# A change to a kernel

A Trainium2 kernel in raw Bass for eight cores. Each change is traced through the code before it is run; then its result is given, and at the end why.

## The inputs

From the reference program:

~~~python
kernel_name = 'mk_seq_preln_d1_jaxref_1024_ed2715'
def setup_inputs(seed: int = 0):
    np.random.seed(seed)
    _w = jnp.asarray
    def _L0_attn_setup():
        import jax, jax.numpy as jnp
        import numpy as np
        B, S, E, H = (2, 2048, 1024, 16)
        D = E // H
        key = jax.random.key(seed)
        ks = jax.random.split(key, 8)
        hidden_states = jax.random.normal(ks[0], (B, S, E), dtype=jnp.float32)
        Wq = jax.random.normal(ks[1], (E, E), dtype=jnp.float32) * 0.02
        Wk = jax.random.normal(ks[2], (E, E), dtype=jnp.float32) * 0.02
        Wv = jax.random.normal(ks[3], (E, E), dtype=jnp.float32) * 0.02
        bq = jnp.zeros((E,), jnp.float32)
        bk = jnp.zeros((E,), jnp.float32)
        bv = jnp.zeros((E,), jnp.float32)
        eye = jnp.eye(E, dtype=jnp.float32)
        Wfq = eye + jax.random.normal(ks[4], (E, E), dtype=jnp.float32) * 0.02
        Wfk = eye + jax.random.normal(ks[5], (E, E), dtype=jnp.float32) * 0.02
        bfq = jnp.zeros((E,), jnp.float32)
        bfk = jnp.zeros((E,), jnp.float32)
        return dict(hidden_states=hidden_states, Wq=Wq, bq=bq, Wk=Wk, bk=bk, Wv=Wv, bv=bv, Wfq=Wfq, bfq=bfq, Wfk=Wfk, bfk=bfk)
    _L0_attn_in = _L0_attn_setup()
    def _L0_ffn_setup():
        import jax, jax.numpy as jnp
        import numpy as np
        HIDDEN = 1024
        INNER = 4096
        def _weight_quant(w):
            scale = 1.0 / jnp.clip(jnp.mean(jnp.abs(w)), 1e-05)
            wq = jnp.clip(jnp.round(w * scale), -1.0, 1.0) / scale
            return w + jax.lax.stop_gradient(wq - w)
        def _act_quant(x):
            scale = 127.0 / jnp.clip(jnp.max(jnp.abs(x), axis=-1, keepdims=True), 1e-05)
            xq = jnp.clip(jnp.round(x * scale), -128.0, 127.0) / scale
            return x + jax.lax.stop_gradient(xq - x)
        def _bitlinear(x, w):
            return jnp.einsum('bsi,oi->bso', _act_quant(x), _weight_quant(w))
        key = jax.random.key(seed)
        k0, k1, k2, k3 = jax.random.split(key, 4)
        x = jax.random.normal(k0, (4, 2048, HIDDEN), dtype=jnp.float32)
        w_gate = jax.random.normal(k1, (INNER, HIDDEN), dtype=jnp.float32) / np.sqrt(HIDDEN)
        w_up = jax.random.normal(k2, (INNER, HIDDEN), dtype=jnp.float32) / np.sqrt(HIDDEN)
        w_down = jax.random.normal(k3, (HIDDEN, INNER), dtype=jnp.float32) / np.sqrt(INNER)
        return {'x': x, 'w_gate': w_gate, 'w_up': w_up, 'w_down': w_down}
    _L0_ffn_in = _L0_ffn_setup()
    _d = {
        "L0_attn_hidden_states": _L0_attn_in["hidden_states"],
        "L0_attn_Wq": _L0_attn_in["Wq"],
        "L0_attn_bq": _L0_attn_in["bq"],
        "L0_attn_Wk": _L0_attn_in["Wk"],
        "L0_attn_bk": _L0_attn_in["bk"],
        "L0_attn_Wv": _L0_attn_in["Wv"],
        "L0_attn_bv": _L0_attn_in["bv"],
        "L0_attn_Wfq": _L0_attn_in["Wfq"],
        "L0_attn_bfq": _L0_attn_in["bfq"],
        "L0_attn_Wfk": _L0_attn_in["Wfk"],
        "L0_attn_bfk": _L0_attn_in["bfk"],
        "L0_ffn_w_gate": _L0_ffn_in["w_gate"],
        "L0_ffn_w_up": _L0_ffn_in["w_up"],
        "L0_ffn_w_down": _L0_ffn_in["w_down"],
    }
    _x0 = _d["L0_attn_hidden_states"]
    _d["L0_attn_hidden_states"] = jax.random.normal(jax.random.fold_in(jax.random.key(seed), 1), (4, 4096, 1024), dtype=_x0.dtype)
    del _x0
    return _d
~~~

## The kernel

This version passes the check below. Parts that the changes do not touch are left out, as marked.

~~~python
import numpy as np
import ml_dtypes
import concourse.bass as bass
import concourse.mybir as mybir
from concourse.bass_utils import run_bass_kernel_spmd
from contextlib import ExitStack
F32 = mybir.dt.float32
F16 = mybir.dt.float16
BF16 = mybir.dt.bfloat16
I32 = mybir.dt.int32
F8 = mybir.dt.float8e4
AX = mybir.AxisListType.X
ALU = mybir.AluOpType
ACTF = mybir.ActivationFunctionType
bfd = ml_dtypes.bfloat16
D = 1024
CH = D // 128
DI = 4096
# ... lines 19 to 21 left out
TQ = 16
TKV = 32
NQ = TQ * 128
ROUND32 = 12582912.0
ROUND16 = 1536.0
DEFER = 5
NWST = 4
NWF = 3
LAG = 3
NXF = 6
class Token:
    def __init__(self, name):
        self.name = name
        self.sem = None
        self.val = None
class Program:
    COUNT = {"tensor": "cPE", "vector": "cDV", "scalar": "cAC",
# ... lines 39 to 44 left out
    def at(self, *name):
        if name not in self.tokens:
            self.tokens[name] = Token(name)
        return self.tokens[name]
    def put(self, eng, fn, after=(), done=None, sem=None):
        by = 16 if sem else 1
        sem = sem or (self.COUNT[eng] if done else None)
        if sem:
            self.count[sem] = self.count.get(sem, 0) + by
        if done:
            tok = self.at(*done)
            assert tok.val is None, done
            tok.sem, tok.val = sem, self.count[sem]
        self.lists[eng].append((fn, tuple(a for a in after if a), sem, by))
    def run(self, eng, e, sems):
        seen = {}
        for fn, after, sem, by in self.lists[eng]:
            need = {}
            for tok in after:
                assert tok.val is not None, tok.name
                if tok.val > seen.get(tok.sem, 0):
                    need[tok.sem] = max(need.get(tok.sem, 0), tok.val)
            seen.update(need)
            need = list(need.items())
# ... lines 69 to 71 left out
            if need:
                inst.wait_op(sems[need[-1][0]], need[-1][1], "sem-ge")
            if sem:
                inst.then_inc(sems[sem], by)
def build_nc():
    nc = bass.Bass("TRN2", target_bir_lowering=False,
                   dynamic_dma_scratch_size=1024)
    P = Program()
    at = P.at
    def ext(name, shape, dt=F32):
        return nc.dram_tensor(name, shape, dt, kind="ExternalInput")
    x_own, x_oth = ext("x_own", [NQ, D]), ext("x_oth", [NQ, D])
    w_in = {n: ext(n, [D, D]) for n in ("wk", "wfkT", "wvT", "wq", "wfqT")}
    bk8, bq8 = ext("bk8", [128, CH]), ext("bq8", [128, CH])
    b_in = {n: ext(n, [D]) for n in ("bfk", "bfq", "bv")}
    wg_in, wu_in = ext("wgT", [D, DI]), ext("wuT", [D, DI])
# ... lines 88 to 94 stand in the diff
        assert top[0] <= 229344, top[0]
        return top[0] - size
    def sb(name, n, dt, off):
        return nc.alloc_sbuf_tensor_at(name, [128, n], dt, offset=off)
    rSM = region(4096)
    rWG, rWU, rWC = region(32768), region(32768), region(32768)
    rWV, rXR, rLG = region(16384), region(16384), region(8192)
    rXT, rXH, rVS = region(16384), region(6144), region(4160)
    rBB, rKV, rTM = region(8192), region(2112), region(4096)
    rBV, rEL, rWS = region(4096), region(2048), region(8192 * NWST)
    rHQ = region(4096)
    identb = sb("identb", 128, BF16, rSM)
    identh = sb("identh", 128, F16, rSM + 256)
    ones = sb("ones", 128, F32, rSM + 512)
    b8 = sb("b8", 2 * CH, F32, rSM + 1024)
    cst = sb("cst", 8, F32, rSM + 1088)
    absc = sb("absc", 48, F32, rSM + 1152)
    msum = sb("msum", 16, F32, rSM + 1344)
# ... lines 113 to 119 stand in the diff
    rden = sb("rden", 16, F32, rSM + 1792)
    bn2 = sb("bn2", 12, F32, rSM + 1856)
    mv2 = sb("mv2", 2, F32, rSM + 1920)
    l2 = sb("l2", 16, F32, rSM + 1952)
    hmx = sb("hmx", 8, F32, rSM + 2016)
    hsc = sb("hsc", 32, F32, rSM + 2176)
    nw = sb("nw", 2, F32, rSM + 2112)
    lnv = sb("lnv", 4, F32, rSM + 2144)
    wnat = sb("wnat", CH * D, BF16, rWG)
    wfT = sb("wfT", CH * D, BF16, rWG + 16384)
    wg8 = sb("wg8", CH * DI, F8, rWG)
    stage = sb("stage", 8 * D, F32, rWU)
    wu8 = sb("wu8", CH * DI, F8, rWU)
    wcq = sb("wcq", CH * D, BF16, rWC)
    wck = sb("wck", CH * D, BF16, rWC + 16384)
    wd8 = sb("wd8", 32 * D, F8, rWC)
    wv = sb("wv", CH * D, BF16, rWV)
# ... lines 137 to 146 stand in the diff
    hqTb = sb("hqTb", DI, BF16, rBB)
    hqTc = sb("hqTc", 2 * D, BF16, rXT + 12288)
    hqTd = sb("hqTd", 2 * D, BF16, rHQ)
# ... lines 150 to 154 left out
    eld = [sb("eld0", D, BF16, rEL), sb("eld1", D, BF16, rVS)]
    bkc = sb("bkc", D, F32, rBB)
    bqc = sb("bqc", D, F32, rBB + 4096)
# ... lines 158 to 162 left out
    def hqT_at(t, c):
        if t % 3 < 2:
            b = (hqTa, hqTb)[t % 3]
        else:
            b, c = (hqTc, hqTd)[c // 16], c % 16
        return b, c * 128
# ... lines 169 to 175 left out
    ps = st.enter_context(nc.psum_tensor("ps", [128, 4096], F32))
# ... lines 177 to 179 left out
    T = ps[:, 2048:2560]
    Tb, Th = T.bitcast(BF16), T.bitcast(F16)
    KB = [ps[:, 2560:3072], ps[:, 3072:3584], ps[:, 3584:4096]]
    def pe(fn, after=(), done=None):
        P.put("tensor", fn, after, done)
    def dv(fn, after=(), done=None):
        P.put("vector", fn, after, done)
    def ac(fn, after=(), done=None):
        P.put("scalar", fn, after, done)
    def gp(fn, after=(), done=None):
# ... lines 190 to 195 stand in the diff
    chunks += [("wfkT", j, 512, 512, wfT) for j in range(CH)]
    chunks += [("wvT", j, 0, D, wv) for j in range(CH)]
# ... lines 198 to 203 left out
    def load_chunk(n):
        name, j, o, k, _ = chunks[n]
        sp(f"dS{n % 8}", stage[:, (n % 8) * D:(n % 8) * D + k],
# ... lines 207 to 210 left out
    def cast_chunk(n, engs="va"):
# ... lines 212 to 216 left out
        after = [at("chunk", n)]
        if n >= NV:
            after.append(at("BK"))
        if on_dve(n):
            dv(lambda e: e.tensor_copy(o_, i_), after, ("cast", n))
        else:
            ac(lambda e: e.activation(o_, i_, ACTF.Copy, bias=0.0, scale=1.0),
               after, ("cast", n))
# ... lines 225 to 233 left out
    units = [(1, w, u) for w in range(2) for u in range(16)]
# ... lines 235 to 237 left out
    units += own
    NA = len(units)
    units += [(1, 2, u) for u in range(8, 16)] + [(2, 2, u) for u in range(16)]
    unit_id = {k: n for n, k in enumerate(units)}
    wslot_of = [n % NWST if n < NA else (n - NA) % NWF
                for n in range(len(units))]
    before = {}
    for n, s in enumerate(wslot_of):
        earlier = [m for m in range(n) if wslot_of[m] == s]
        before[n] = at("unit", earlier[-1]) if earlier else None
    last_x = max(m for m in range(len(units)) if wslot_of[m] == NWST - 1)
# ... lines 249 to 251 left out
    def unit_load(n):
        ps_, w, u = units[n]
        dst = wslot(n)
        if w == 2:
            dst = dst.rearrange("p (c i) -> p c i", i=D)
        sp(f"dW{wslot_of[n]}", dst, unit_src(w, u), [before[n]], ("wld", n))
    def unit_gp(n):
        ps_, w, u = units[n]
        if ps_ == 2:
            b = wslot(n)
            gp(lambda e: e.tensor_scalar(
                b, b, msum[:, 4 + w:5 + w], ROUND32, op0=ALU.mult,
                op1=ALU.add), [at("wld", n), at("scale", w)], ("usc", n))
    def unit_ac(n):
        ps_, w, u = units[n]
        b = wslot(n)
        if ps_ == 1:
            k = 16 * w + u
            ac(lambda e: e.activation(
                b, b, ACTF.Abs, bias=0.0, scale=1.0,
                accum_out=absc[:, k:k + 1]), [at("wld", n)], ("unit", n))
        else:
            o = unit_dst(w, u)
            after = [at("usc", n)]
            if w == 0 and u == 0:
                after += [at("CQ", 8)]
            if w == 1 and u == 0:
                after += [at("cast", len(chunks) - 1),
                          at("cast", len(chunks) - 2)]
            if w == 2 and u == 0:
                after += [at("Q", TQ - 1)]
            ac(lambda e: e.activation(
                o, b, ACTF.Sign, bias=cst[:, 1:2], scale=1.0,
                saturate=False), after, ("unit", n))
    def mean_dv1(w):
        dv(lambda e: e.reduce_sum(msum[:, w:w + 1],
                                  absc[:, 16 * w:16 * w + 16], axis=AX),
           [at("unit", unit_id[1, w, 15])], ("msum", w))
    def mean_pe(w, tfree):
        pe(lambda e: e.matmul(T[:, 0:1], ones[...], msum[:, w:w + 1],
                              start=True, stop=True),
           [at("msum", w), tfree], ("MN", w))
    def mean_dv2(w):
        dv(lambda e: e.tensor_scalar(
            msum[:, 12 + w:13 + w], T[:, 0:1], 1.0 / (D * DI), EPS,
            op0=ALU.mult, op1=ALU.max), [at("MN", w)], ("mean", w))
        dv(lambda e: e.reciprocal(msum[:, 4 + w:5 + w],
                                  msum[:, 12 + w:13 + w]),
           [at("mean", w)], ("scale", w))
        f = 1.0 / 127.0 if w < 2 else 1.0
        dv(lambda e: e.tensor_scalar(
            msum[:, 8 + w:9 + w], msum[:, 12 + w:13 + w], f, None,
            op0=ALU.mult), [at("mean", w)], ("deq", w))
    slot_units = {}
    n0 = 0
    for i in range(TKV):
        left, slots = (32 - n0, TQ - i) if i < TQ else (NA - n0, TKV - i)
# ... lines 309 to 318 stand in the diff
        t, src = (i, x_oth) if i < TQ else (i - TQ, x_own)
        return src.ap()[t * 128:(t + 1) * 128, :]
    slot_q = {i: i - TQ for i in range(TQ, TKV - DEFER)}
    late_q = list(range(TQ - DEFER, TQ))
    cq_slot = {4 + m: m for m in range(9)}
    item_no = [0]
# ... lines 325 to 332 stand in the diff
            for c in range(CH):
                l_, r_ = lhs(c), rhs(c, h)
                pe(lambda e, h=h, c=c, l_=l_, r_=r_: e.matmul(
                    AB[b][:, 512 * h:512 * h + 512], l_, r_,
                    start=(c == 0), stop=(c == CH - 1)),
                   (list(after) + [bank_free[b], also_free[b]])
                   if h == 0 and c == 0 else (),
                   done if h == 1 and c == CH - 1 else None)
        bank_free[b] = freed
# ... lines 342 to 359 left out
    item("BK", brep_lhs(0), w_rhs(wfT), [at("brep", 0)], ("BK",), at("BKe"))
    t_free = [at("CKe", 4, 1)]
    def pe_xt(i):
        for c in range(CH):
            pe(lambda e, c=c: e.transpose(
                Tb[:, c * 128:(c + 1) * 128], xh[:, c * 128:(c + 1) * 128],
                identb[...]),
# ... lines 367 to 380 stand in the diff
            o = KB[pr // 3][:, PSTR * (pr % 3):PSTR * (pr % 3) + 129]
            pe(lambda e, pr=pr, o=o: e.matmul(
# ... lines 383 to 385 left out
                stop=(i == TKV - 1 and pr in (2, 5, 7))),
# ... lines 387 to 389 left out
    def pe_k(i):
        item(("K", i), x_lhs(i), w_rhs(wck),
             [at("XTe", i), at("CKe", 7, 1), at("CKe", 6, 1)],
             ("K", i), at("TK", i))
# ... lines 394 to 402 stand in the diff
                                           c * D + m * 128 + 128],
                 w_rhs(wfT), [cast_of("wq", 7), cast_of("wfqT", 7)],
                 ("CQ", m), at("CQe", m))
        else:
            item(("CQ", 8), brep_lhs(1), w_rhs(wfT), [at("brep", 1)],
                 ("CQ", 8), at("CQe", 8))
    pe_xt(0)
    pe_k(0)
    pe_xt(1)
# ... lines 412 to 419 stand in the diff
            pe_cq(cq_slot[i])
        if i in mean_at:
            mean_pe(mean_at[i], t_free[0])
            t_free[0] = at("mean", mean_at[i])
        if i == TKV - 1:
            pe_q(late_q[0])
        elif i:
            pe_k(i + 1)
        pe_kv(i)
# ... lines 429 to 435 stand in the diff
            pe(lambda e, k=k, pr=pr: e.matmul(
                bank[:, PSTR * k:PSTR * k + PSTR],
                eld[t % 2][:, pr * 128:pr * 128 + 128],
                kvs[:, pr * PSTR:pr * PSTR + PSTR],
                start=(k == 0), stop=(pr in (2, 5, 7))),
               [at("eld", t), at("kvs", 0), at("kvs", 2), free]
               if k == 0 else (),
               ("ctx", t, part) if pr in (2, 5, 7) else None)
    def pe_at(t):
        for c in range(CH):
            pe(lambda e, c=c: e.transpose(
                Th[:, c * 128:(c + 1) * 128], aq16[:, c * 128:(c + 1) * 128],
                identh[...]),
# ... lines 449 to 463 stand in the diff
            pe(lambda e, c=c, b=b, o=o: e.matmul(
# ... lines 465 to 484 stand in the diff
            pe(lambda e, c=c: e.matmul(
                out, a[:, c * 128:c * 128 + 128],
                w8[:, c * DI + 512 * oc:c * DI + 512 * oc + 512],
# ... lines 488 to 520 stand in the diff
        s = i % 4
        sp(f"dX{s}", xr[:, s * D:(s + 1) * D], xsrc(i),
           [at("XH", i - 4) if i >= 4 else None], ("x", i))
    def load_bias(n, dst, done):
        sp("dC1", dst[...], b_in[n].ap().rearrange("(a d) -> a d", a=1)
           .broadcast_to([128, D]), (), done)
    for n in range(8):
        load_chunk(n)
    sp("dC2", b8[:, 0:CH], bk8.ap())
    sp("dC2", b8[:, CH:2 * CH], bq8.ap(), (), ("b8",))
    for n in range(8, NK):
        load_chunk(n)
    sp("dC0", identb[...], id_b.ap())
    sp("dC0", identh[...], id_h.ap(), (), ("ids",))
    load_x(0)
    load_bias("bfk", bkc, None)
# ... lines 537 to 540 left out
    for n in range(NK + 4, NV):
        load_chunk(n)
# ... lines 543 to 551 stand in the diff
                load_chunk(n)
        if i + 4 < TKV:
# ... lines 554 to 566 stand in the diff
        elif t < NXF:
            free = at("unit", last_x)
        else:
            free = at("yst", t - NXF)
        s = t % NXF
        sp(f"dX{s}" if s < 4 else f"dF{s}", xf(t), xsrc(TQ + t), [free],
           ("x2in", t))
# ... lines 574 to 596 stand in the diff
            load_xf(t + 3)
    for t in range(TQ - LAG, TQ):
        store_y(t)
    P.put("sync", lambda e: e.nop(),
          [at("yst", t) for t in range(TQ - NXF, TQ)])
# ... lines 602 to 611 left out
    def ac_r(i):
        s = i % 4
        ac(lambda e: e.activation(
            lnv[:, s:s + 1], mv[:, 2 * s + 1:2 * s + 2], ACTF.Ln,
            bias=cst[:, 0:1], scale=1.0), [at("mv", i), at("memset")],
           ("lnv", i))
        ac(lambda e: e.activation(
            rr[:, s:s + 1], lnv[:, s:s + 1], ACTF.Exp, bias=0.0,
            scale=-0.5), [at("lnv", i)], ("r", i))
# ... lines 621 to 625 left out
           [at("r", i), at("XT", i - 1) if i else None], ("XH", i))
    def dv_xte(i):
# ... lines 628 to 662 stand in the diff
           [at("EK", i)], ("rz", i))
    def dv_cqe(m):
        b = AB[item_bank[("CQ", m)]]
        if m < 8:
            dv(lambda e: e.tensor_copy(wcq[:, m * D:(m + 1) * D], b),
               [at("CQ", m)], ("CQe", m))
        else:
            dv(lambda e: e.tensor_tensor(bqc[...], bqc[...], b, op=ALU.add),
               [at("CQ", m), at("biases")], ("CQe", m))
# ... lines 672 to 676 left out
    def cke(mi, h):
# ... lines 678 to 682 left out
        else:
            ac(lambda e: e.activation(o, b, ACTF.Copy, bias=0.0, scale=1.0),
# ... lines 685 to 707 left out
    dv(lambda e: e.tensor_tensor(bkc[...], bkc[...], AB[item_bank["BK"]],
                                 op=ALU.add),
# ... lines 710 to 720 left out
        cast_chunk(n)
    for i in range(TKV):
# ... lines 723 to 730 stand in the diff
        if i + 3 < TKV:
            dv_stats(i + 3)
        if i in mean_at:
            mean_dv1(mean_at[i])
# ... lines 735 to 740 stand in the diff
            dv_tk(i + 1)
        if i + 2 < TKV:
            dv_xte(i + 2)
    dv_tq(late_q[0])
    def kvs_evac(put, name):
        banks = (0,) if name == 0 else (1, 2)
        for b in banks:
            npr = 3 if b < 2 else 2
            pv = KB[b][:, 0:npr * PSTR].rearrange("p (c k) -> p c k", k=PSTR)
            kv = kvs[:, 3 * b * PSTR:(3 * b + npr) * PSTR].rearrange(
                "p (c k) -> p c k", k=PSTR)
            for h in range(2):
                p0 = 64 * h
                put(kv[p0:p0 + 64, :, p0:p0 + 64],
                    pv[p0:p0 + 64, :, p0:p0 + 64], None)
                put(kv[p0:p0 + 64, :, 128 + h:129 + h],
                    pv[p0:p0 + 64, :, 128:129],
# ... lines 758 to 763 stand in the diff
        r = rden[:, 6 * part:6 * part + 2 * npr]
        pv = bank[:, 0:npr * PSTR].rearrange("p (c k) -> p c k", k=PSTR)
        o = tmp[:, 384 * part:384 * part + npr * 128]
        x2 = xf(t, 384 * part, 384 * part + npr * 128)
        dv(lambda e: e.reciprocal(
            r.rearrange("p (c k) -> p c k", k=2), pv[:, :, 128:130]),
           [at("ctx", t, part)], ("rden", t, part))
        dv(lambda e: e.tensor_tensor(
            o.rearrange("p (c h k) -> p c h k", h=2, k=64),
            pv[:, :, 0:128].rearrange("p c (h k) -> p c h k", k=64),
            r.rearrange("p (c h k) -> p c h k", h=2, k=1)
            .broadcast_to([128, npr, 2, 64]), op=ALU.mult),
           [at("rden", t, part)], ("cm", t, part))
        dv(lambda e: e.tensor_tensor(x2, x2, o, op=ALU.add),
           [at("cm", t, part), at("xb", t)], ("x2", t, part))
    def rsqrt(y, t):
        v, q = nw[:, 0:1], nw[:, 1:2]
        dv(lambda e: e.tensor_scalar(v, mv2[:, 1:2], EPS, None, op0=ALU.add),
# ... lines 782 to 785 left out
        dv(lambda e: e.tensor_scalar(
            y.bitcast(I32), q.bitcast(I32), -1.0, float(0x5f3759df),
            op0=ALU.mult, op1=ALU.add), [at("nw", t, 1)], ("nw", t, 2))
        for k in range(3):
# ... lines 790 to 792 left out
            dv(lambda e: e.tensor_scalar(
                q, q, -0.5, 1.5, op0=ALU.mult, op1=ALU.add),
               [at("nw", t, 3 * k + 3)], ("nw", t, 3 * k + 4))
# ... lines 796 to 804 stand in the diff
                bn2[:, 6 * h:6 * h + 6], x2[:, 512 * h:512 * h + 512]),
               xall, ("bn2", t, h))
        dv(lambda e: e.bn_aggr(mv2[...], bn2[...]),
           [at("bn2", t, 0), at("bn2", t, 1)], ("mv2", t))
# ... lines 809 to 816 stand in the diff
        dv(lambda e: e.tensor_scalar(
            l2[:, s + 2:s + 3], l2[:, s + 1:s + 2], l2[:, s:s + 1], EPS,
            op0=ALU.mult, op1=ALU.max), [at("mx2", t), at("r2", t)],
           ("mxr", t))
        dv(lambda e: e.reciprocal(l2[:, s + 3:s + 4], l2[:, s + 2:s + 3]),
           [at("mxr", t)], ("imx", t))
        dv(lambda e: e.tensor_scalar(
            l2[:, s + 4:s + 5], l2[:, s + 3:s + 4], l2[:, s:s + 1], 127.0,
            op0=ALU.mult, op1=ALU.mult), [at("imx", t)], ("f2", t))
        for k in range(2):
            dv(lambda e, k=k: e.tensor_scalar(
                l2[:, s + 5 + k:s + 6 + k], l2[:, s + 2:s + 3],
                msum[:, 8 + k:9 + k], None, op0=ALU.mult),
               [at("mxr", t), at("deq", k)], ("sgu", t, k))
    def ac_aq(t):
        s = 8 * (t % 2)
        ac(lambda e: e.activation(
            aq16[...], tmp[...], ACTF.Copy, bias=ROUND16,
            scale=l2[:, s + 4:s + 5]),
           [at("f2", t), at("AT", t - 1) if t else None], ("aq16", t))
    def dv_aqt(t):
        s = t % 2
        dv(lambda e: e.tensor_scalar(
            aqT[:, s * D:(s + 1) * D], Th, -ROUND16, None, op0=ALU.add),
# ... lines 841 to 853 stand in the diff
            d = 8 * (t % 4)
            dv(lambda e: e.tensor_scalar(
                hsc[:, d + 3:d + 4], hsc[:, d + 1:d + 2], msum[:, 10:11],
                None, op0=ALU.mult), [at("hc", t), at("deq", 2)],
               ("dsc", t))
        dv(lambda e: e.scalar_tensor_tensor(
            x2, KB[1 + h], hsc[:, 8 * (t % 4) + 3:8 * (t % 4) + 4], x2,
            op0=ALU.mult, op1=ALU.add),
           [at("down", t, h), at("dsc", t)], ("y", t, h))
    def dv_h(t, oc):
        s, s2, k = 8 * (t % 2), 4 * (t % 2), oc // 2
        sl = silu[:, (oc % 2) * 512:(oc % 2) * 512 + 512]
        dv(lambda e: e.scalar_tensor_tensor(
            hmid[:, 512 * oc:512 * oc + 512], U[oc % 2], l2[:, s + 6:s + 7],
            sl, op0=ALU.mult, op1=ALU.mult),
           [at("U", t, oc), at("silu", t, oc), at("sgu", t, 1),
            at("hq", t - 1, k) if t else None], ("h", t, oc))
# ... lines 871 to 875 left out
    def dv_hscale(t):
# ... lines 877 to 882 left out
            op0=ALU.max, op1=ALU.mult), [at("hm", t)], ("hc", t))
# ... lines 884 to 912 stand in the diff
            bias=nm[:, i % 2:i % 2 + 1], scale=1.0,
            accum_out=zk[:, i % 2:i % 2 + 1]),
           [at("MK", i), at("KV", i - 2) if i >= 2 else None], ("EK", i))
    def ac_ve(i):
        s = i % 2
        b = AB[item_bank[("V", i)]]
        ac(lambda e: e.activation(
            vst[:, s * 1040:(s + 1) * 1040]
            .rearrange("p (c k) -> p c k", k=PSTR)[:, :, 0:128],
            b.rearrange("p (c k) -> p c k", k=128), ACTF.Copy, bias=0.0,
            scale=rz[:, s:s + 1]),
           [at("V", i), at("rz", i), at("KV", i - 2) if i >= 2 else None],
           ("VE", i))
        ac(lambda e: e.activation(
            vst[:, s * 1040:(s + 1) * 1040]
            .rearrange("p (c k) -> p c k", k=PSTR)[:, :, 128:129],
            rz[:, s:s + 1].rearrange("p (c k) -> p c k", c=1)
# ... lines 930 to 940 stand in the diff
        us = slot_units[i]
# ... lines 942 to 945 left out
        for n in us[0:1]:
            unit_ac(n)
        if i + 3 < TKV:
            ac_r(i + 3)
        if i in slot_q:
            ac_eq(slot_q[i])
        for n in us[1:]:
            unit_ac(n)
        if 0 < i < TKV - 1:
            ac_ek(i + 1)
    ac_eq(late_q[0])
# ... lines 957 to 971 stand in the diff
            silu[:, (oc % 2) * 512:(oc % 2) * 512 + 512], G[oc % 2],
# ... lines 973 to 1010 stand in the diff
        if i == TKV - 2:
# ... lines 1012 to 1021 stand in the diff
    with nc.Block() as blk:
        blk.tensor(lambda e: P.run("tensor", e, sems))
        blk.vector(lambda e: P.run("vector", e, sems))
        blk.scalar(lambda e: P.run("scalar", e, sems))
        blk.gpsimd(lambda e: P.run("gpsimd", e, sems))
        blk.sync(lambda e: P.run("sync", e, sems))
    st.close()
    return nc
def _layouts(inputs):
    def f32(n):
        return np.asarray(inputs[n], np.float32)
    hs = f32("L0_attn_hidden_states")
    B, S, _ = hs.shape
    half = S // 2
    base = {
        "wk": np.ascontiguousarray(f32("L0_attn_Wk")),
        "wfkT": np.ascontiguousarray(f32("L0_attn_Wfk").T),
        "wvT": np.ascontiguousarray(f32("L0_attn_Wv").T),
        "wq": np.ascontiguousarray(f32("L0_attn_Wq")),
        "wfqT": np.ascontiguousarray(f32("L0_attn_Wfq").T),
        "bk8": np.ascontiguousarray(f32("L0_attn_bk").reshape(CH, 128).T),
        "bq8": np.ascontiguousarray(f32("L0_attn_bq").reshape(CH, 128).T),
# ... lines 1044 to 1046 left out
        "wgT": np.ascontiguousarray(f32("L0_ffn_w_gate").T),
        "wuT": np.ascontiguousarray(f32("L0_ffn_w_up").T),
        "wdT": np.ascontiguousarray(f32("L0_ffn_w_down").T),
# ... lines 1050 to 1053 left out
    for c in range(2 * B):
        b, h = c // 2, c % 2
        m = dict(base)
        m["x_own"] = np.ascontiguousarray(hs[b, h * half:(h + 1) * half])
        m["x_oth"] = np.ascontiguousarray(hs[b, (1 - h) * half:(2 - h) * half])
        maps.append(m)
    return maps
def kernel(**inputs):
    nc = build_nc()
    res = run_bass_kernel_spmd(nc, _layouts(inputs), core_ids=list(range(8)))
# ... lines 1064 to 1070 left out
~~~

## The check

Each version is built for the chip and then run in the instruction-level simulator with its race detector on. The run must end, and the outputs must be finite and agree with the reference within bounds. A version can fail by a data race, a semaphore race, a deadlock, NaN or inf, wrong values, a read of memory that it has not written, or a refusal by the build. The simulator fills memory that was never written with NaN and refuses most reads of bytes that still belong to an earlier tile. The race detector takes semaphore waits and drains, with what follows from them, as order. Queue order serves between TensorE's matmuls and transposes, except in the row-tile case below; on another engine it does not order a compute instruction's write after an earlier compute instruction's read, whatever the distance. It also counts as data races, when nothing orders them, two engines on one PSUM bank and 32-partition quadrant, reads included; two matmuls from different row tiles of one tiling mode into one bank and quadrant; and two Pool instructions in which different Q7 cores both read or both write the same 16 partitions, the cores being counted from each operand's start partition. A wait on an engine's compute instruction covers its earlier compute instructions. Most reads of SBUF or PSUM bytes last written under another tensor's name are refused, padding included.

## Change 1, to the kernel above

~~~diff
--- before.py
+++ after.py
@@ -88,7 +88,8 @@
     wd_in = ext("wdT", [DI, D])
     id_b, id_h = ext("id_b", [128, 128], BF16), ext("id_h", [128, 128], F16)
     y_out = nc.dram_tensor("y", [NQ, D], F32, kind="ExternalOutput")
-    s_eqT = nc.dram_tensor("s_eqT", [NQ, D], BF16, kind="Internal")
+    s_eq = nc.dram_tensor("s_eq", [TQ * D, 128], BF16, kind="Internal")
+    s_hq = nc.dram_tensor("s_hq", [2 * DI, 128], BF16, kind="Internal")
     top = [1152]
     def region(size):
         top[0] += size
@@ -113,7 +114,7 @@
     bnst = sb("bnst", 4 * 12, F32, rSM + 1408)
     mv = sb("mv", 4 * 2, F32, rSM + 1600)
     rr = sb("rr", 4, F32, rSM + 1632)
-    nm = sb("nm", 4, F32, rSM + 1664)
+    nm = sb("nm", 8, F32, rSM + 1664)
     zk = sb("zk", 2, F32, rSM + 1696)
     rz = sb("rz", 2, F32, rSM + 1728)
     ks = sb("ks", 8, F32, rSM + 1760)
@@ -137,10 +138,12 @@
     hmid = sb("hmid", DI, F32, rWV)
     xr = sb("xr", 4 * D, F32, rXR)
     lg = sb("lg", 2 * D, F32, rLG)
+    lgb = sb("lgb", D, F32, rBB)
+    lgh = sb("lgh", D, F32, rHQ)
     hq16 = sb("hq16", DI, F16, rLG)
+    hqs = sb("hqs", DI, BF16, rLG)
     xT = sb("xT", 5 * D, BF16, rXT)
-    eq = sb("eq", D, BF16, rXT + 10240)
-    eqT = sb("eqT", 2 * D, BF16, rXT + 12288)
+    eq = sb("eq", 2 * D, BF16, rXT + 12288)
     brep = sb("brep", 2 * CH * 128, BF16, rXT + 12288)
     silu = sb("silu", 2 * 512, F32, rXT + 8192)
     hqTa = sb("hqTa", DI, BF16, rXT)
@@ -190,6 +193,11 @@
         P.put("gpsimd", fn, after, done)
     def sp(sem, out, in_, after=(), done=None):
         P.put("sync", lambda e: e.dma_start(out, in_), after, done, sem)
+    def spt(sem, out, in_, after=(), done=None):
+        P.put("sync", lambda e: e.dma_start(out, in_, transpose=True), after,
+              done, sem)
+    def acd(sem, out, in_, after=(), done=None):
+        P.put("scalar", lambda e: e.dma_start(out, in_), after, done, sem)
     chunks = []
     for j in range(CH):
         chunks += [("wk", j, 0, D, wnat), ("wfkT", j, 0, 512, wfT)]
@@ -309,10 +317,10 @@
         k = 0 if i < 3 else -(-left // slots)
         slot_units[i] = list(range(n0, n0 + k))
         n0 += k
-    ffn_units = {0: list(range(NA, NA + 8))}
-    for t in range(3):
-        a, b = NA + 8 + 16 * t // 3, NA + 8 + 16 * (t + 1) // 3
-        ffn_units[t + 1] = list(range(a, b))
+    ffn_units = {0: list(range(NA, NA + 5)),
+                 1: list(range(NA + 5, NA + 11)),
+                 2: list(range(NA + 11, NA + 17)),
+                 3: list(range(NA + 17, NA + 24))}
     unit_slot = {n: i for i, l in slot_units.items() for n in l}
     mean_at = {unit_slot[unit_id[1, w, 15]] + 1: w for w in range(2)}
     def xsrc(i):
@@ -325,8 +333,8 @@
     bank_free = [at("CKe", 1, 1), at("CKe", 3, 1)]
     also_free = [at("CKe", 0, 1), at("CKe", 2, 1)]
     item_bank = {}
-    def item(key, lhs, rhs, after, done, freed):
-        b = item_no[0] % 2
+    def item(key, lhs, rhs, after, done, freed, bank=None):
+        b = item_no[0] % 2 if bank is None else bank
         item_no[0] += 1
         item_bank[key] = b
         for h in range(2):
@@ -367,14 +375,6 @@
                [at("XH", i), at("ids"), t_free[0]] if c == 0 else (),
                ("XT", i) if c == CH - 1 else None)
         t_free[0] = at("XTe", i)
-    def pe_qt(t):
-        for c in range(CH):
-            pe(lambda e, c=c: e.transpose(
-                Tb[:, c * 128:(c + 1) * 128], eq[:, c * 128:(c + 1) * 128],
-                identb[...]),
-               [at("EQ", t), t_free[0]] if c == 0 else (),
-               ("QT", t) if c == CH - 1 else None)
-        t_free[0] = at("QE", t)
     def pe_kv(i):
         s = i % 2
         for pr in range(NPAIR):
@@ -394,9 +394,9 @@
     def pe_v(i):
         item(("V", i), x_lhs(i), w_rhs(wv),
              [cast_of("wvT", 6), cast_of("wvT", 7)], ("V", i), at("VC", i))
-    def pe_q(t):
+    def pe_q(t, bank=None):
         item(("Q", t), x_lhs(TQ + t), w_rhs(wcq), [at("CQe", 7)], ("Q", t),
-             at("TQ", t))
+             at("TQ", t), bank)
     def pe_cq(m):
         if m < 8:
             item(("CQ", m), lambda c: wnat[:, c * D + m * 128:
@@ -412,8 +412,6 @@
     pe_k(1)
     for i in range(TKV):
         pe_v(i)
-        if i - 1 in slot_q:
-            pe_qt(slot_q[i - 1])
         if i in slot_q:
             pe_q(slot_q[i])
         if i in cq_slot:
@@ -429,7 +427,6 @@
         if i + 2 < TKV:
             pe_xt(i + 2)
     pe_q(late_q[1])
-    pe_qt(late_q[0])
     def pe_ctx(t, part, bank, free):
         prs = range(3 * part, min(3 * part + 3, NPAIR))
         for k, pr in enumerate(prs):
@@ -449,15 +446,6 @@
                [at("aq16", t), t_free[0]] if c == 0 else (),
                ("AT", t) if c == CH - 1 else None)
         t_free[0] = at("aqT", t)
-    def pe_ht(t, g):
-        for c in range(CH):
-            cc = g * CH + c
-            pe(lambda e, c=c, cc=cc: e.transpose(
-                Th[:, c * 128:(c + 1) * 128],
-                hq16[:, cc * 128:cc * 128 + 128], identh[...]),
-               [at("hq", t, g), t_free[0]] if c == 0 else (),
-               ("HT", t, g) if c == CH - 1 else None)
-        t_free[0] = at("hqT", t, g)
     def pe_down(t, h):
         for c in range(32):
             b, o = hqT_at(t, c)
@@ -465,20 +453,17 @@
                 KB[1 + h], b[:, o:o + 128],
                 wd8[:, c * D + 512 * h:c * D + 512 * h + 512],
                 start=(c == 0), stop=(c == 31)),
-               [at("hqT", t, c // 8), at("unit", len(units) - 1),
-                at("y", t - 1, h) if t else None],
+               [at("hqT", t, c // 16), at("unit", len(units) - 1),
+                at("y", t - 1, h) if t else at("cm", 0, 1 + h)],
                ("down", t, h) if c == 31 else None)
-    gfree = {0: [at("TQ", TQ - 2), at("TQ", TQ - 1)]}
-    gfree[1] = gfree[0]
-    ufree = dict(gfree)
     for p in range(3):
         pe_ctx(0, p, KB[p], None)
     pe_q(late_q[2])
-    pe_qt(late_q[1])
-    pe_q(late_q[3])
-    pe_qt(late_q[2])
-    pe_q(late_q[4])
+    pe_q(late_q[3], 0)
+    pe_q(late_q[4], 1)
     pe_at(0)
+    gfree = {0: [at("TQ", late_q[3])], 1: [at("TQ", late_q[3])]}
+    ufree = {0: [at("TQ", late_q[4])], 1: [at("TQ", late_q[4])]}
     def pe_half(t, oc, out, w8, after, done):
         a = aqT[:, (t % 2) * D:(t % 2 + 1) * D]
         for c in range(CH):
@@ -488,33 +473,29 @@
                 start=(c == 0), stop=(c == CH - 1)),
                after if c == 0 else (), done if c == CH - 1 else None)
     WL = unit_id[2, 1, 15]
+    CB = [KB[0], T, KB[0]]
     for t in range(TQ):
-        if t == 1:
-            mean_pe(2, t_free[0])
-            t_free[0] = at("mean", 2)
         for oc in range(8):
             b = oc % 2
             pe_half(t, oc, G[b], wg8,
                     gfree[b] + [at("aqT", t), at("unit", WL)], ("G", t, oc))
             pe_half(t, oc, U[b], wu8, ufree[b], ("U", t, oc))
             gfree[b], ufree[b] = [at("silu", t, oc)], [at("h", t, oc)]
-            if t == 0 and oc < 2:
-                pe_qt(late_q[3 + oc])
-            if t >= 1 and oc < 4:
-                pe_ht(t - 1, oc)
-            if t + 1 < TQ and 1 <= oc <= 3:
-                free = at("cm", t + 1, oc - 2) if oc > 1 else at("cm", t, 2)
-                pe_ctx(t + 1, oc - 1, KB[0], free)
+            if t == 1 and oc == 3:
+                mean_pe(2, t_free[0])
+                t_free[0] = at("mean", 2)
+            if t + 1 < TQ and oc == 0:
+                pe_ctx(t + 1, 0, CB[0], at("cm", t, 2))
+                pe_ctx(t + 1, 1, CB[1], t_free[0])
+                t_free[0] = at("cm", t + 1, 1)
+            if t + 1 < TQ and oc == 1:
+                pe_ctx(t + 1, 2, CB[2], at("cm", t + 1, 0))
+            if t + 1 < TQ and oc == 6:
+                pe_at(t + 1)
         if t >= LAG:
             pe_down(t - LAG, 0)
-        if t + 1 < TQ:
-            pe_at(t + 1)
-        if t >= LAG:
             pe_down(t - LAG, 1)
     for t in range(TQ - LAG, TQ):
-        if t == TQ - 1:
-            for g in range(4):
-                pe_ht(t, g)
         pe_down(t, 0)
         pe_down(t, 1)
     def load_x(i):
@@ -543,9 +524,6 @@
     load_x(3)
     load_bias("bfq", bqc, None)
     load_bias("bv", bvb, ("biases",))
-    def store_eq(t):
-        sp(f"dE{t % 2}", s_eqT.ap()[t * 128:(t + 1) * 128, :],
-           eqT[:, (t % 2) * D:(t % 2 + 1) * D], [at("QE", t)], ("eqs", t))
     for i in range(TKV):
         if i < 4:
             for n in range(NV + 4 * i, NV + 4 * i + 4):
@@ -554,13 +532,11 @@
             load_x(i + 4)
         for n in slot_units[i]:
             unit_load(n)
-        if i - 2 in slot_q:
-            store_eq(slot_q[i - 2])
     def load_eld(t):
         free = (at("ctx", t - 2, 2) if t >= 2 else
                 (at("KV", TKV - 1) if t == 1 else None))
-        sp(f"dL{t % 2}", eld[t % 2][...], s_eqT.ap()[t * 128:(t + 1) * 128, :],
-           [at("eqs", t), free], ("eld", t))
+        spt(f"dL{t % 2}", eld[t % 2][...], s_eq.ap()[t * D:(t + 1) * D, :],
+            [at("eqs", t), free], ("eld", t))
     def load_xf(t):
         if t < 4:
             free = at("XH", TKV - 4 + t)
@@ -574,23 +550,39 @@
     def store_y(t):
         sp(f"dY{t % NXF}", y_out.ap()[t * 128:(t + 1) * 128, :], xf(t),
            [at("y", t, 0), at("y", t, 1)], ("yst", t))
+    def move_hq(t, h):
+        r = s_hq.ap()[(t % 2) * DI + 2048 * h:(t % 2) * DI + 2048 * h + 2048, :]
+        sp(f"dH{h}", r.rearrange("(c n) k -> n c k", n=128),
+           hqs[:, 2048 * h:2048 * h + 2048].rearrange(
+               "p (c k) -> p c k", k=128),
+           [at("hqs", t, 2 * h), at("hqs", t, 2 * h + 1),
+            at("hqT", t - 2, h) if t >= 2 else None], ("hst", t, h))
+    def load_hq(t, h):
+        r = s_hq.ap()[(t % 2) * DI + 2048 * h:(t % 2) * DI + 2048 * h + 2048, :]
+        b, o = hqT_at(t, 16 * h)
+        spt(f"dG{h}", b[:, o:o + 2048], r,
+            [at("hst", t, h), at("down", t - 3, 1) if t >= 3 else None,
+             at("Q", TQ - 1), at("EQ", TQ - 1), at("eqs", TQ - 1),
+             at("eqs", TQ - 2)], ("hqT", t, h))
+    late_units = [n for t in range(4) for n in ffn_units[t]]
     load_eld(0)
     for t in range(4):
         load_xf(t)
-    load_eld(1)
-    late_units = [n for t in range(4) for n in ffn_units[t]]
     for n in late_units[:NWF]:
         unit_load(n)
-    for t in late_q:
-        store_eq(t)
+    load_eld(1)
     load_xf(4)
     load_xf(5)
     for t in range(TQ):
         if t + 2 < TQ:
             load_eld(t + 2)
         for n in ffn_units.get(t, []):
-            if n >= NA + NWF:
-                unit_load(n)
+            if n + NWF < len(units):
+                unit_load(n + NWF)
+        for h in range(2):
+            move_hq(t, h)
+        for h in range(2):
+            load_hq(t, h)
         if t >= LAG:
             store_y(t - LAG)
         if NXF <= t + 3 < TQ:
@@ -628,35 +620,34 @@
         s = i % 5
         dv(lambda e: e.tensor_copy(xT[:, s * D:(s + 1) * D], Tb),
            [at("XT", i)], ("XTe", i))
-    def dv_qte(t):
-        s = t % 2
-        dv(lambda e: e.tensor_copy(eqT[:, s * D:(s + 1) * D], Tb),
-           [at("QT", t), at("eqs", t - 2) if t >= 2 else at("CQ", 8)],
-           ("QE", t))
-    def dv_logits(key, col, lgi, bias, after, done, done_max, between=None):
+    def dv_logits(key, o, bias, after, done):
         b = AB[item_bank[key]]
-        o = lg[:, lgi * D:(lgi + 1) * D]
         dv(lambda e: e.tensor_tensor(o, b, bias[...], op=ALU.add),
            after, done)
-        if between:
-            between(0)
+    def dv_max(o, col, after, done):
         dv(lambda e: e.reduce_max(nm[:, col:col + 1], o, axis=AX,
-                                  negate=True), [at(*done)], done_max)
+                                  negate=True), after, done)
     def dv_tk(i):
-        dv_logits(("K", i), i % 2, 0, bkc,
+        o = lg[:, 0:D]
+        dv_logits(("K", i), o, bkc,
                   [at("K", i), at("BKe"), at("EK", i - 1) if i else None],
-                  ("TK", i), ("MK", i))
-    def dv_tq(t, between=None):
-        k = t % 2 if t in late_q else 1
-        if t not in late_q or t == late_q[0]:
-            prev = [at("EQ", t - 1) if t else None, at("EK", TKV - 1)
-                    if t in late_q else None]
-        else:
-            prev = [at("EQ", max(t - 2, late_q[0] - 1)),
-                    at("EK", TKV - 1)]
-        dv_logits(("Q", t), 2 + t % 2, k, bqc,
-                  [at("Q", t), at("CQe", 8)] + prev, ("TQ", t), ("MQ", t),
-                  between)
+                  ("TK", i))
+        dv_max(o, i % 2, [at("TK", i)], ("MK", i))
+    lg1 = lg[:, D:2 * D]
+    lq_at = {t: (lg1, [at("EQ", t - 1) if t else None])
+             for t in range(TQ - DEFER + 1)}
+    lq_at[late_q[1]] = (lg[:, 0:D], [at("EK", TKV - 1)])
+    lq_at[late_q[2]] = (lgb[...], [at("TK", TKV - 1)])
+    lq_at[late_q[3]] = (lg1, [at("EQ", late_q[0])])
+    lq_at[late_q[4]] = (lgh[...], [])
+    def dv_tq(t):
+        o, free = lq_at[t]
+        dv_logits(("Q", t), o, bqc, [at("Q", t), at("CQe", 8)] + free,
+                  ("TQ", t))
+    def dv_mq(t):
+        dv_max(lq_at[t][0], 2 + t % 6,
+               [at("TQ", t), at("EQ", t - 6) if t >= 6 else None],
+               ("MQ", t))
     def dv_rz(i):
         s = i % 2
         dv(lambda e: e.reciprocal(rz[:, s:s + 1], zk[:, s:s + 1]),
@@ -723,8 +714,6 @@
         dv_rz(i)
         if i + 2 < TKV:
             dv_xh(i + 2)
-        if i - 1 in slot_q:
-            dv_qte(slot_q[i - 1])
         if i < 4:
             for n in range(NV + 4 * i, NV + 4 * i + 4):
                 cast_chunk(n, "v")
@@ -735,6 +724,7 @@
             mean_dv2(mean_at[i])
         if i in slot_q:
             dv_tq(slot_q[i])
+            dv_mq(slot_q[i])
         if i in cq_slot:
             dv_cqe(cq_slot[i])
         if 0 < i < TKV - 1:
@@ -758,6 +748,7 @@
                     ("kvs", b) if h and b in (0, 2) else None)
     kvs_evac(lambda o, i_, done: dv(
         lambda e: e.tensor_copy(o, i_), [at("KV", TKV - 1)], done), 0)
+    dv_mq(late_q[0])
     dv_tq(late_q[1])
     def dv_ctx(t, part, bank):
         npr = 3 if part < 2 else 2
@@ -796,9 +787,8 @@
             dv(lambda e: e.tensor_tensor(y, y, q, op=ALU.mult),
                [at("nw", t, 3 * k + 4)],
                ("nw", t, 3 * k + 5) if k < 2 else ("r2", t))
-    def dv_ln2(t):
+    def dv_ln2a(t):
         x2 = xf(t)
-        s = 8 * (t % 2)
         xall = [at("x2", t, p) for p in range(3)]
         for h in range(2):
             dv(lambda e, h=h: e.bn_stats(
@@ -809,8 +799,12 @@
         dv(lambda e: e.tensor_scalar(
             tmp[...], x2, mv2[:, 0:1], None, op0=ALU.subtract),
            [at("mv2", t), at("aq16", t - 1) if t else None], ("xc", t))
+    def dv_ln2b(t):
         if t:
+            s = 8 * (t % 2)
             rsqrt(l2[:, s:s + 1], t)
+    def dv_ln2c(t):
+        s = 8 * (t % 2)
         dv(lambda e: e.tensor_reduce(
             l2[:, s + 1:s + 2], tmp[...], axis=AX, op=ALU.max,
             apply_absolute_value=True), [at("xc", t)], ("mx2", t))
@@ -841,13 +835,12 @@
            [at("AT", t)], ("aqT", t))
     for p in range(3):
         dv_ctx(0, p, KB[p])
-    dv_qte(late_q[0])
-    dv_ln2(0)
+    dv_ln2a(0)
     dv_tq(late_q[2])
-    dv_qte(late_q[1])
+    dv_ln2c(0)
     dv_tq(late_q[3])
-    dv_qte(late_q[2])
-    dv_tq(late_q[4], dv_aqt)
+    dv_aqt(0)
+    dv_tq(late_q[4])
     def dv_y(t, h):
         x2 = xf(t, 512 * h, 512 * h + 512)
         if h == 0:
@@ -884,29 +877,35 @@
         dv(lambda e: e.reciprocal(hsc[:, s + 2:s + 3], hsc[:, s + 1:s + 2]),
            [at("hc", t)], ("hs", t))
     for t in range(TQ):
-        if t == 1:
-            mean_dv1(2)
-            mean_dv2(2)
         for oc in range(8):
             dv_h(t, oc)
             if t == 0 and oc < 2:
-                dv_qte(late_q[3 + oc])
-            if t + 1 < TQ and 1 <= oc <= 3:
-                dv_ctx(t + 1, oc - 1, KB[0])
-            if t + 1 < TQ and oc == 4:
-                dv_ln2(t + 1)
+                dv_mq(late_q[1 + 2 * oc])
+                dv_mq(late_q[2 + 2 * oc])
+            if t == 1 and oc == 3:
+                mean_dv1(2)
+                mean_dv2(2)
+            if t + 1 < TQ:
+                if oc == 0:
+                    dv_ctx(t + 1, 0, CB[0])
+                    dv_ctx(t + 1, 1, CB[1])
+                if oc == 1:
+                    dv_ctx(t + 1, 2, CB[2])
+                if oc == 2:
+                    dv_ln2a(t + 1)
+                if oc == 3:
+                    dv_ln2b(t + 1)
+                if oc == 4:
+                    dv_ln2c(t + 1)
+                if oc == 6:
+                    dv_aqt(t + 1)
         dv_hscale(t)
         if t >= LAG:
             dv_y(t - LAG, 0)
-        if t + 1 < TQ:
-            dv_aqt(t + 1)
-        if t >= LAG:
             dv_y(t - LAG, 1)
-    for t in range(TQ - LAG, TQ - 1):
+    for t in range(TQ - LAG, TQ):
         dv_y(t, 0)
         dv_y(t, 1)
-    dv_y(TQ - 1, 0)
-    dv_y(TQ - 1, 1)
     def ac_ek(i):
         ac(lambda e: e.activation(
             ek[:, (i % 2) * D:(i % 2 + 1) * D], lg[:, 0:D], ACTF.Exp,
@@ -930,11 +929,16 @@
             .broadcast_to([128, NPAIR, 1]), ACTF.Copy, bias=0.0, scale=1.0),
            (), ("VC", i))
     def ac_eq(t):
-        k = t % 2 if t in late_q else 1
+        k = t % 2
         ac(lambda e: e.activation(
-            eq[...], lg[:, k * D:(k + 1) * D], ACTF.Exp,
-            bias=nm[:, 2 + t % 2:3 + t % 2], scale=1.0),
-           [at("MQ", t), at("QT", t - 1) if t else None], ("EQ", t))
+            eq[:, k * D:(k + 1) * D], lq_at[t][0], ACTF.Exp,
+            bias=nm[:, 2 + t % 6:3 + t % 6], scale=1.0),
+           [at("MQ", t), at("eqs", t - 2) if t >= 2 else at("CQ", 8)],
+           ("EQ", t))
+        acd(f"dE{k}", s_eq.ap()[t * D:(t + 1) * D, :].rearrange(
+            "(c n) k -> n c k", n=128),
+            eq[:, k * D:(k + 1) * D].rearrange("p (c k) -> p c k", k=128),
+            [at("EQ", t)], ("eqs", t))
     ac_ek(0)
     ac_ek(1)
     for i in range(TKV):
@@ -957,15 +961,12 @@
     kvs_evac(lambda o, i_, done: ac(
         lambda e: e.activation(o, i_, ACTF.Copy, bias=0.0, scale=1.0),
         [at("KV", TKV - 1), at("memset")], done), 2)
-    ac_eq(late_q[1])
     ac(lambda e: e.activation(lnv[:, 0:1], mv2[:, 1:2], ACTF.Ln,
                               bias=cst[:, 0:1], scale=1.0),
        [at("mv2", 0)], ("lnv2",))
     ac(lambda e: e.activation(l2[:, 0:1], lnv[:, 0:1], ACTF.Exp, bias=0.0,
                               scale=-0.5), [at("lnv2")], ("r2", 0))
     ac_aq(0)
-    for t in late_q[2:]:
-        ac_eq(t)
     def ac_silu(t, oc):
         s = 8 * (t % 2)
         ac(lambda e: e.activation(
@@ -973,38 +974,47 @@
             ACTF.Silu, bias=0.0, scale=l2[:, s + 5:s + 6]),
            [at("G", t, oc), at("sgu", t, 0),
             at("h", t, oc - 2) if oc >= 2 else
-            at("h", t - 1, oc + 6) if t else
-            (at("QT", TQ - 1) if oc else None)],
+            at("h", t - 1, oc + 6) if t else at("Q", late_q[2])],
            ("silu", t, oc))
-    def ac_hqt(t, g):
-        b, o = hqT_at(t, 8 * g)
-        ac(lambda e: e.activation(
-            b[:, o:o + D], Th, ACTF.Copy, bias=-ROUND16, scale=1.0),
-           [at("HT", t, g), at("eqs", TQ - 1), at("eqs", TQ - 2),
-            at("down", t - 3, 1) if t >= 3 else None], ("hqT", t, g))
     def ac_hq(t, g):
         s = 8 * (t % 4)
         ac(lambda e: e.activation(
             hq16[:, g * D:(g + 1) * D], hmid[:, g * D:(g + 1) * D],
             ACTF.Copy, bias=ROUND16, scale=hsc[:, s + 2:s + 3]),
-           [at("hs", t), at("HT", t - 1, 3) if t else None], ("hq", t, g))
+           [at("hs", t)] + ([at("hst", t - 1, g // 2)] if t else
+                            [at("EQ", TQ - 4), at("EQ", TQ - 2)]),
+           ("hq", t, g))
     for t in range(TQ):
         us = ffn_units.get(t, [])
+        early = 0 < t <= LAG
         for oc in range(8):
-            ac_silu(t, oc)
-            if t >= 1 and oc < 4:
-                ac_hqt(t - 1, oc)
-            if t + 1 < TQ and oc == 6:
+            if early and oc < 2:
+                ac_hq(t - 1, 2 * oc)
+                if oc == 0:
+                    ac_hq(t - 1, 1)
+                    ac_silu(t, 0)
+                else:
+                    ac_silu(t, 1)
+                    ac_hq(t - 1, 3)
+            else:
+                ac_silu(t, oc)
+            if t == 0 and oc == 1:
+                for q in late_q[1:]:
+                    ac_eq(q)
+            if t + 1 < TQ and oc == 5:
                 ac_aq(t + 1)
-            for n in us[oc:oc + 1]:
-                unit_ac(n)
-        for g in range(4):
-            ac_hq(t, g)
-    for g in range(4):
-        ac_hqt(TQ - 1, g)
+            if oc and us[oc - 1:oc]:
+                unit_ac(us[oc - 1])
+        if t >= LAG:
+            for g in range(4):
+                ac_hq(t, g)
     def gp_xb(t):
         gp(lambda e: e.tensor_tensor(xf(t), xf(t), bvb[...], op=ALU.add),
            [at("x2in", t), at("biases")], ("xb", t))
+    def gp_hqs(t, g):
+        gp(lambda e: e.tensor_scalar(
+            hqs[:, g * D:(g + 1) * D], hq16[:, g * D:(g + 1) * D],
+            -ROUND16, None, op0=ALU.add), [at("hq", t, g)], ("hqs", t, g))
     for i in range(TKV):
         for n in slot_units[i]:
             unit_gp(n)
@@ -1012,10 +1022,15 @@
             gp_xb(0)
     gp_xb(1)
     for t in range(TQ):
+        if t:
+            for g in range(4):
+                gp_hqs(t - 1, g)
         if t + 2 < TQ:
             gp_xb(t + 2)
         for n in ffn_units.get(t, []):
             unit_gp(n)
+    for g in range(4):
+        gp_hqs(TQ - 1, g)
     names = sorted(P.count)
     for n in names:
         sems[n] = st.enter_context(nc.semaphore(n))
~~~

### Trace

1. Hunks in order.
 - DRAM: `s_eqT` becomes `s_eq` [16384,128] plus `s_hq` [8192,128].
 - `nm` grows to 8 columns. New names are `lgb` (rBB), `lgh` (rHQ) and `hqs` (rLG, over `hq16`). `eq` takes two slots at rXT+12288.
 - `spt` (SP transpose DMA) and `acd` (ACT DMA) are added.
 - `ffn_units` is split 5/6/6/7. `item` takes a bank.
 - PE transposes `pe_qt` and `pe_ht` go. Context parts use KB[0], T, KB[0]. `pe_at` moves to oc 6.
 - SP gains `move_hq` (dH0/dH1) and `load_hq` (dG0/dG1).
 - DVE splits logits from max, and layer norm into a, b, c. ACT stores `eq` on dE0/dE1. Pool gains `gp_hqs`.

2. Layout of the first round trip. The store writes row c*128+n, column k, from `eq[n, c*128+k]`. The transpose of [1024,128] gives `eld[k, c*128+n]`, the layout the old Tb copy gave. The destination is SBUF and the dtype 2 bytes, with 1024 rows. `load_hq` turns 2048 rows into 2048 columns. For t=2, `hqT_at(2,16h)` gives hqTc or hqTd at offset 0, which fits 2*D. Values and shapes agree.

3. Do two transpose streams overlap? Both `load_eld` and `load_hq` are issued from SP, one stream. The ACT and SP stores are plain copies. The Trainium skill's corruption case needs two streams, so it does not arise.

4. `eq` over `brep`: t=0 and 1 wait `at("CQ", 8)`, the last brep reader. Later slots wait `at("eqs", t - 2)`, so dE0 never has two DMAs in flight: store 2 follows EQ 2, which waited for store 0.

5. Logit buffers. Q 0..11 use lg1 after EQ t-1. Q 12 uses lg0 after EK 31. Q 13 uses `lgb` over bkc after TK 31, the last bkc read. Q 14 uses lg1 after EQ 11. Q 15 uses rHQ, first touched here; hqTd is loaded only after EQ 15. `nm` ends at byte 1696, where `zk` begins, and column reuse waits EQ t-6. All close.

6. xT region. silu takes rXT+8192..12288, which overlaps xT slot 4 only. Its last tile is i=29, that is Q 13, and the wait is `at("Q", late_q[2])`, Q 13. `load_hq` waits Q 15, EQ 15 and eqs 14 and 15, which cover hqTa, hqTb (over bqc and lgb) and hqTc.

7. PSUM. Part 1 of context 1 in T waits `t_free[0]` = aqT 0, then sets it to cm(1,1). Part 2 in KB[0] waits cm(1,0). `pe_at(1)` waits cm(1,1). At t=1 the mean matmul after oc 3 waits cm(2,1), and `pe_at(2)` waits mean 2. `down(0,h)` waits cm(0,1+h). G now waits TQ 14 (AB[0]) and U waits TQ 15 (AB[1]). The mapping of G and U to AB is left out; the forced banks 0 and 1 fit G inside AB[0] and U inside AB[1], without proving it.

8. Does the earlier context write tmp under ACT's read? `dv_ctx(t+1,0)` follows `dv_aqt(t)` on DVE, whose wait on AT(t) implies aq16(t). Closed.

9. Prologue deadlock? PE runs Q13, Q14, Q15, AT 0. DVE runs ln2a, TQ13, ln2c, TQ14, aqT, TQ15. Q15 in bank 1 needs only an earlier TQ, at latest TQ13. ACT computes r2 and aq16 without needing EQ 12. The late maxes follow h(0,0) and h(0,1), and ACT's late exps follow silu(0,1). No cycle.

10. Late units. SP iteration 0 loads NA+3..NA+7; the last waits unit NA+4, done at ACT t=0, oc 5. Iteration 1 loads NA+8..NA+13. Unit NA+7 runs at t=1, oc 3 after silu(1,3), so the mean on DVE and PE proceeds and Pool scales NA+8. Iteration 3 loads the last, NA+23, consumed at oc 7 before down(0). `move_hq(0)` needs Pool iteration 1, which is reached since units NA..NA+4 have no Pool work. It moves on.

11. hq path. ACT does hq 0, 1, 2 at the heads of t=1, 2, 3 and hq 3 at the end of t=3, so each tile comes once. hq16 half h waits `hst(t-1,h)`. Pool writes hqs in place after reading hq16, exact integers for BF16, and SP reads only the name hqs. For dH0, move t+1 follows hqs(t+1), then hq(t+1), then `hst(t,0)`: ordered.

12. dG0: may two loads be in flight? Load 0 brings the count to 16, load 1 to 32. Load 1 waits hst(1,0), and Q 15, EQ 15, eqs 15 and 14; for t>=3 also `down(t-3,1)`. hst(1,0) follows hqs(1), then hq(1), then hst(0,0), and h(1,·). None waits hqT(0,0). Its waiters are down(0,·), at the end of PE t=3, and `move_hq(2,0)`, which SP issues after load 1.

13. Middle trip, t=7. SP has learned hqT(5,0) by `move_hq(7,0)`. Load 7 waits down(4,1), which knows hqT(4). No wait of load 7 names hqT(6,0). The next SP waits, y(3) and yst(3), know only hqT(3). At t=15 it is the same: hqT(13) is waited for, hqT(14) is not.

14. Consequence. `down(0,0)` waits dG0 >= 16, a count that two loads on dG0 could fill between them if nothing ordered them. The Trainium skill's DMA page says this of two DMAs in flight on one semaphore, and that SP's issue order is not completion order. dC0, dC1 and dC2 differ, as far as printed, in that only the group's last count carries a token. No printed line has load t+1 wait on hqT(t).

15. Remaining: `aqT` slot reuse follows AT(t+1), later on PE than G and U of t-1. `s_hq` reuse waits hqT(t-2,h). The l2 and hsc rewrites follow h tokens on DVE. Nothing more turns up.

16. Weighing. Data order, names and layouts hold in the printed lines. The one place left in doubt is dG0/dG1, which have intermediate waits, while load t+1 does not wait on hqT(t). The forecast is a semaphore race there. The doubt is whether the detector orders increments of one queue's transposes.

Verdict before the run: it fails with a semaphore race (chance of passing: 32 in 100).

### Result

The version passed the check. It also gave the right result on a Trainium2 chip.

## Why change 1 passed

A near version deadlocked:

~~~text
DeadlockException: Deadlock detected!
simulate(): machine quiescent with 10 timeline(s) still parked — deadlock:
  Core 0: SP waits for ACT, ACT waits for PL, PL waits for SP.
  Core 0: SP is stuck at I-7852 (DMACopy, kernel.py:195): cAC (Sem100) is 273 and must be >= 274. ACT I-7201 (Activation, kernel.py:291) would add 1, but ACT is stuck at it; 241 more instructions would add to it.
  Core 0: ACT is stuck at I-7201 (Activation, kernel.py:291): cGP (Sem102) is 31 and must be >= 33. PL I-7591 (TensorTensor, kernel.py:1012) would add 1, but comes 1 instruction after I-7590, where PL is stuck; 96 more instructions would add to it.
[cut]
~~~

From that version to this one:

~~~diff
--- before.py
+++ after.py
@@ -566,9 +566,9 @@
              at("eqs", TQ - 2)], ("hqT", t, h))
     late_units = [n for t in range(4) for n in ffn_units[t]]
-    for n in late_units[:NWF]:
-        unit_load(n)
     load_eld(0)
     for t in range(4):
         load_xf(t)
+    for n in late_units[:NWF]:
+        unit_load(n)
     load_eld(1)
     load_xf(4)
~~~

The riskiest place is the order of SP's queue between the last weight units and the FFN loop. `load_xf(0)` must be issued before the loads `for n in late_units[:NWF]`. Those loads reuse weight slots and wait on `before[n]`, an ACT count. ACT's last scaled unit in the prologue waits on `usc` from Pool. Pool runs `gp_xb(0)` at `i == TKV - 2`, ahead of the last slot's `unit_gp`, and it waits on `x2in` 0, which only `load_xf(0)` supplies.

The near version put the unit loads first. Its message fits this. SP is stuck at a DMA needing cAC 274. ACT's I-7201 would supply it but needs cGP 33. Pool stands at 31, at I-7590, one before a TensorTensor, I-7591. That is `gp_xb(0)`, the first `gp_xb` in Pool's queue and, as far as printed, Pool's only kind of TensorTensor; it would make 32, with the last `unit_gp` making 33. The 96 further increments agree: that one `unit_gp`, then 15 of `gp_xb`, 64 of `gp_hqs` and 16 of the FFN's `unit_gp`. The message says that Pool waits for SP, where `load_xf(0)` is queued behind the stuck DMA.

In this version `load_xf(0)` waits only on `at("XH", TKV - 4 + t)`, that is XH 28, so Pool gets its tile and the chain opens. The rule, in-order queues with blocking waits, comes from the code and the message.

The trace in hindsight. Steps 12 to 14 and 16 turned a suspected hazard into the forecast. The printed code does leave `load_hq(1, 0)` without a wait on hqT(0,0), and the passing version still has this. The detector did not report it; why is not shown. What was assumed unchecked is that it treats two transposes from one SP queue as the DMA page treats two DMAs on one semaphore; step 16 raised that doubt. Step 13 also misread SP's waits after load 7: at t=7 `store_y(t - LAG)` waits on y(4) and `load_xf(t + 3)` on yst(4), which know hqT(4), not hqT(3). Neither orders load 7 after load 6. The page's hazard is not refuted by a pass.

Steps 9 and 10 are the omission. Step 9 left SP and Pool out of its deadlock check, and step 10 said "It moves on" without `gp_xb(0)` or the position of `load_xf` before `late_units[:NWF]`. Following `before[n]`, `usc`, `gp_xb(0)` and `x2in` would have closed the real risk before the run.

To carry over. When loads on an in-order DMA queue are moved, follow each blocking wait through the other engines' queues and check that none needs a load issued later on the same queue. Report two unordered DMAs in flight on one semaphore, with a wait for less than their total, as a chip hazard.
